# Final-pair tail of the last stage: probability evacuation, residual add and output store spread over other engines

A Trainium2 kernel in raw Bass, reviewed for correctness before it was run.

## The reference

~~~python
import numpy as np
import jax
import jax.numpy as jnp
def _softmax(x, axis=-1):
    return jax.nn.softmax(x, axis=axis)
def _gelu(x):
    return jax.nn.gelu(x, approximate=True)
def _silu(x):
    return jax.nn.silu(x)
def _sigmoid(x):
    return jax.nn.sigmoid(x)
def _layernorm(x, axis=-1, eps=1e-05):
    m = jnp.mean(x, axis=axis, keepdims=True)
    v = jnp.var(x, axis=axis, keepdims=True)
    return (x - m) / jnp.sqrt(v + eps)
def _scatter_add(tgt, idx, src, axis=0):
    return tgt.at[idx].add(src)
def _segment_sum(src, seg, n):
    return jax.ops.segment_sum(src, seg, n)
kernel_name = 'mk_vit_tower_d1_tok_img2048_r4_ff6c5d'
def setup_inputs(seed: int=0):
    np.random.seed(seed)
    _w = jnp.asarray
    def _rec_inputs():
        import jax
        import jax.numpy as jnp
        _rk = jax.random.key(seed)
        x = -0.00286756 + 0.998052 * jax.random.normal(jax.random.fold_in(_rk, 1), (16, 192, 64, 2), jnp.float32)
        return x
    x = _rec_inputs()
    def _L0_tok_setup():
        import jax, jax.numpy as jnp
        import numpy as np
        H = 192
        N = 64
        CH = 1
        NSSM = 192
        L_VAL = 512
        key = jax.random.key(seed)
        k_dt, k_C = jax.random.split(key, 2)
        log_dt = np.log(0.001) + jax.random.uniform(k_dt, (H,), dtype=jnp.float32) * (np.log(0.1) - np.log(0.001))
        B_ri = jnp.concatenate([jnp.ones((NSSM, N, 1), jnp.float32), jnp.zeros((NSSM, N, 1), jnp.float32)], axis=-1)
        inv_A_real = jnp.full((NSSM, N), np.log(0.5), dtype=jnp.float32)
        A_imag = jnp.tile(np.pi * jnp.arange(N, dtype=jnp.float32)[None, :], (NSSM, 1))
        C_ri = jax.random.normal(k_C, (CH, H, N, 2), dtype=jnp.float32)
        return {'log_dt': log_dt, 'B_ri': B_ri, 'inv_A_real': inv_A_real, 'A_imag': A_imag, 'C_ri': C_ri, 'L': L_VAL}
    _L0_tok_all = _L0_tok_setup()
    _L0_tok_in = {k: v for k, v in _L0_tok_all.items() if k in ('log_dt', 'B_ri', 'inv_A_real', 'A_imag')}
    del _L0_tok_all
    def _L0_attn_setup():
        import jax, jax.numpy as jnp
        import numpy as np
        H = 8
        DK = 64
        DV = 128
        EPS = 1e-05
        ROPE_BASE = 10000.0
        def _rope(x):
            B, T, h, d = x.shape
            inv_freq = 1.0 / ROPE_BASE ** (jnp.arange(0, d, 2, dtype=jnp.float32) / d)
            t = jnp.arange(T, dtype=jnp.float32)
            freqs = t[:, None] * inv_freq[None, :]
            cos = jnp.cos(freqs)[None, :, None, :]
            sin = jnp.sin(freqs)[None, :, None, :]
            x1, x2 = (x[..., :d // 2], x[..., d // 2:])
            return jnp.concatenate([x1 * cos - x2 * sin, x2 * cos + x1 * sin], axis=-1)
        key = jax.random.key(seed)
        ks = jax.random.split(key, 7)
        hidden = 512
        B, T = (2, 512)
        w = 0.02
        return {'hidden_states': jax.random.normal(ks[0], (B, T, hidden), jnp.float32), 'Wq': jax.random.normal(ks[1], (hidden, H * DK), jnp.float32) * w, 'Wk': jax.random.normal(ks[2], (hidden, H * DK), jnp.float32) * w, 'Wv': jax.random.normal(ks[3], (hidden, H * DV), jnp.float32) * w, 'Wg': jax.random.normal(ks[4], (hidden, H * DV), jnp.float32) * w, 'Wo': jax.random.normal(ks[5], (H * DV, hidden), jnp.float32) * w, 'g_norm_weight': jnp.ones((DV,), jnp.float32)}
    _L0_attn_all = _L0_attn_setup()
    _L0_attn_in = {k: v for k, v in _L0_attn_all.items() if k in ('Wq', 'Wk', 'Wv', 'Wg', 'Wo', 'g_norm_weight')}
    del _L0_attn_all
    def _L0_ffn_setup():
        import jax, jax.numpy as jnp
        import numpy as np
        import math
        N_EMBD = 512
        N_HEAD = 16
        HEAD_DIM = N_EMBD // N_HEAD
        B, T = (2, 512)
        key = jax.random.key(seed)
        k1, k2, k3 = jax.random.split(key, 3)
        x = jax.random.normal(k1, (B, T, N_EMBD), dtype=jnp.float32)
        W_gate = jax.random.normal(k2, (N_HEAD, N_EMBD), dtype=jnp.float32) * 0.02
        W_qkv = jax.random.normal(k3, (3 * N_EMBD, N_EMBD), dtype=jnp.float32) * 0.02
        return {'x': x, 'W_gate': W_gate, 'W_qkv': W_qkv}
    _L0_ffn_all = _L0_ffn_setup()
    _L0_ffn_in = {k: v for k, v in _L0_ffn_all.items() if k in ('W_gate', 'W_qkv')}
    del _L0_ffn_all
    return {'x': x, 'L0_tok_log_dt': _L0_tok_in['log_dt'], 'L0_tok_B_ri': _L0_tok_in['B_ri'], 'L0_tok_inv_A_real': _L0_tok_in['inv_A_real'], 'L0_tok_A_imag': _L0_tok_in['A_imag'], 'L0_attn_Wq': _L0_attn_in['Wq'], 'L0_attn_Wk': _L0_attn_in['Wk'], 'L0_attn_Wv': _L0_attn_in['Wv'], 'L0_attn_Wg': _L0_attn_in['Wg'], 'L0_attn_Wo': _L0_attn_in['Wo'], 'L0_attn_g_norm_weight': _L0_attn_in['g_norm_weight'], 'L0_ffn_W_gate': _L0_ffn_in['W_gate'], 'L0_ffn_W_qkv': _L0_ffn_in['W_qkv']}
def reference(x, L0_tok_log_dt, L0_tok_B_ri, L0_tok_inv_A_real, L0_tok_A_imag, L0_attn_Wq, L0_attn_Wk, L0_attn_Wv, L0_attn_Wg, L0_attn_Wo, L0_attn_g_norm_weight, L0_ffn_W_gate, L0_ffn_W_qkv):
    import jax
    import jax.numpy as jnp
    def _L0_tok_ref(log_dt, B_ri, inv_A_real, A_imag, C_ri, L):
        import jax, jax.numpy as jnp
        import numpy as np
        H = 192
        N = 64
        CH = 1
        NSSM = 192
        L_VAL = 512
        dt = jnp.exp(log_dt)
        A = -jnp.exp(inv_A_real) + 1j * A_imag
        rep = H // A.shape[0]
        A = jnp.tile(A, (rep, 1))
        B = B_ri[..., 0] + 1j * B_ri[..., 1]
        B = jnp.tile(B, (rep, 1))[None]
        C = C_ri[..., 0] + 1j * C_ri[..., 1]
        C = (B[:, None, :, :] * C).reshape(-1, H, N)
        dtA = A * dt[:, None]
        C = C * (jnp.exp(dtA) - 1.0) / A
        ell = jnp.arange(L, dtype=jnp.float32)
        V = jnp.exp(dtA[:, :, None] * ell)
        K = 2.0 * jnp.einsum('chn,hnl->chl', C, V).real
        return K.astype(jnp.float32)
    def _L0_attn_ref(hidden_states, Wq, Wk, Wv, Wg, Wo, g_norm_weight):
        import jax, jax.numpy as jnp
        import numpy as np
        H = 8
        DK = 64
        DV = 128
        EPS = 1e-05
        ROPE_BASE = 10000.0
        def _rope(x):
            B, T, h, d = x.shape
            inv_freq = 1.0 / ROPE_BASE ** (jnp.arange(0, d, 2, dtype=jnp.float32) / d)
            t = jnp.arange(T, dtype=jnp.float32)
            freqs = t[:, None] * inv_freq[None, :]
            cos = jnp.cos(freqs)[None, :, None, :]
            sin = jnp.sin(freqs)[None, :, None, :]
            x1, x2 = (x[..., :d // 2], x[..., d // 2:])
            return jnp.concatenate([x1 * cos - x2 * sin, x2 * cos + x1 * sin], axis=-1)
        B, T, _ = hidden_states.shape
        q = (hidden_states @ Wq).reshape(B, T, H, DK)
        k = (hidden_states @ Wk).reshape(B, T, H, DK)
        v = (hidden_states @ Wv).reshape(B, T, H, DV)
        g = (hidden_states @ Wg).reshape(B, T, H, DV)
        q = _rope(q)
        k = _rope(k)
        gamma = 1.0 - jnp.exp2(-5.0 - jnp.arange(H, dtype=jnp.float32))
        idx = jnp.arange(T)
        diff = idx[:, None] - idx[None, :]
        causal = diff >= 0
        log2g = jnp.log2(gamma)[:, None, None]
        D = jnp.where(causal[None], jnp.exp2(log2g * jnp.where(causal, diff, 0)[None]), 0.0)
        scale = DK ** (-0.5)
        scores = jnp.einsum('bihd,bjhd->bhij', q * scale, k) * D[None]
        o = jnp.einsum('bhij,bjhd->bihd', scores, v)
        rms = jax.lax.rsqrt(jnp.mean(o * o, axis=-1, keepdims=True) + EPS)
        o = o * rms * g_norm_weight
        o = o * (g * jax.nn.sigmoid(g))
        return o.reshape(B, T, H * DV) @ Wo
    def _L0_ffn_ref(x, W_gate, W_qkv):
        import jax, jax.numpy as jnp
        import numpy as np
        import math
        N_EMBD = 512
        N_HEAD = 16
        HEAD_DIM = N_EMBD // N_HEAD
        B, T = (2, 512)
        Bb, Tt, C = x.shape
        H, hd = (N_HEAD, HEAD_DIM)
        gating = jax.nn.softmax(x @ W_gate.T, axis=-1)
        idx = jnp.argmax(gating, axis=-1)
        indicator = jax.nn.one_hot(idx, H, dtype=gating.dtype)
        top1_val = jnp.max(gating, axis=-1, keepdims=True)
        gating_top1 = indicator * top1_val
        qkv = x @ W_qkv.T
        q, k, v = jnp.split(qkv, 3, axis=-1)
        k = k.reshape(Bb, Tt, H, hd)
        v = v.reshape(Bb, Tt, H, hd)
        k_shared = jnp.einsum('bth,bthd->btd', indicator, k)
        v_shared = jnp.einsum('bth,bthd->btd', gating_top1, v)
        q = q.reshape(Bb, Tt, H, hd).transpose(0, 2, 1, 3)
        att = jnp.einsum('bhqd,bkd->bhqk', q, k_shared) * (1.0 / math.sqrt(hd))
        causal = jnp.tril(jnp.ones((Tt, Tt), dtype=bool))
        att = jnp.where(causal[None, None, :, :], att, -jnp.inf)
        att = jax.nn.softmax(att, axis=-1)
        y = jnp.einsum('bhqk,bkd->bhqd', att, v_shared)
        y = y.transpose(0, 2, 1, 3).reshape(Bb, Tt, C)
        return y
    h = _L0_tok_ref(L0_tok_log_dt, L0_tok_B_ri, L0_tok_inv_A_real, L0_tok_A_imag, x, 512)
    h = h + _L0_attn_ref(_layernorm(h, axis=-1), L0_attn_Wq, L0_attn_Wk, L0_attn_Wv, L0_attn_Wg, L0_attn_Wo, L0_attn_g_norm_weight)
    h = h + _L0_ffn_ref(_layernorm(h, axis=-1), L0_ffn_W_gate, L0_ffn_W_qkv)
    return h
_drawn_inputs = setup_inputs
def setup_inputs(seed=0):
    import zlib
    import numpy as np
    out = dict(_drawn_inputs(seed))
    spreads = {'L0_tok_inv_A_real': (-0.6931471824645996, 0.2), 'L0_attn_g_norm_weight': (1.0, 0.2)}
    factors = {}
    for name, (base, spread) in spreads.items():
        noise = np.random.default_rng([zlib.crc32(name.encode()), seed]).standard_normal(out[name].shape)
        drawn = base * np.exp(spread * noise) if base else spread * noise
        out[name] = jnp.asarray(drawn.astype(out[name].dtype))
    for name, factor in factors.items():
        out[name] = (out[name] * factor).astype(out[name].dtype)
    return out
~~~

## The kernel before

This version passed the check below.

Parts that the change does not touch are left out, as marked.

~~~python
from contextlib import ExitStack
from dataclasses import dataclass
import numpy as np
import concourse.bass as bass
from concourse import mybir
F32 = mybir.dt.float32
F32R = mybir.dt.float32r
BF16 = mybir.dt.bfloat16
ALU = mybir.AluOpType
ACT = mybir.ActivationFunctionType
AX = mybir.AxisListType.X
P = 128
BATCH, T, D = 16, 192, 512
NS = 64
PAIRS = BATCH // 2
TP = 2 * T
NT = TP // P
KC = D // P
EPS = 1e-5
UNITS = 4
HCH = 16
NCH = T // HCH
HALF = HCH // 2
NB0, NB1, NA = 16, 8, 4
NL = NB0 + NB1 + NA
AC = NA * BATCH
NU = T // HALF
LEAD = 4
NP = 6
RH, RK, RV = 8, 64, 128
HG = RH // 2
SW = 512
FH, FD = 16, 32
PI = float(np.pi)
INV_2PI = float(np.float32(1.0 / (2.0 * np.pi)))
ROUND = float(1.5 * 2 ** 23)
# ... lines 37 to 39 left out
SCALE_F = float(FD) ** -0.5
# ... lines 41 to 57 left out
class Chain:
    def __init__(self, eng, signal, i):
        self.eng, self.counts, self.i, self.n = eng, signal, i, 0
    def then(self, instruction):
        self.n += 1
        instruction.then_inc(self.counts.sem, 1)
        self.eng.wait_ge(self.counts.sem, self.counts.at(self.i, self.n))
    def done(self):
        assert self.n == self.counts.per, (self.n, self.counts.per)
def bcast(ap, axis, n):
# ... lines 68 to 71 left out
def stage_p(nc, sem, sb, psum, ident, d):
# ... lines 73 to 75 left out
    NTRIG = 2 * HCH * NL
# ... lines 77 to 79 left out
    NBAS = 2 * HALF * NB1 * NB0
# ... lines 81 to 165 left out
    AB = [0, 1]
    RB, XB = 2, 3
    PB = [4, 5, 6, 7]
    WQ, WK, WV, WG = 0, 1, 2, 4
# ... lines 170 to 331 left out
    def vector(dve):
# ... lines 333 to 339 left out
        V = nc.vector
# ... lines 341 to 444 left out
        def gates(u, f):
            dve.wait_ge(tanh.sem, tanh.of(u, f + 1))
            bank = PB[(6 * u[1] + 4 + f) % 4]
            V.scalar_tensor_tensor(gs[:, f], gs[:, f], 1.0, psum[:, bank, :], ALU.add, ALU.mult).then_inc(gated.sem, 1)
        def slot(u):
            if valid(step_of(u, -1)):
# ... lines 451 to 483 left out
    def gpsimd(pool):
        for s in (decayed, xy_ready, xy_chain, m_chain, m_ready, basis_sum, pool_n, rstd, rope_rows):
            s.prime(pool)
        G = nc.gpsimd
# ... lines 488 to 499 left out
        def corners(c):
# ... lines 501 to 511 left out
            G.tensor_tensor(xy[:, q, 0], xyt[:, 0], xyt[:, 1], ALU.add)
            G.tensor_tensor(xy[:, q, 1], xyt[:, 2], xyt[:, 3], ALU.add).then_inc(xy_ready.sem, 1)
            pool.wait_ge(xy_ready.sem, chunk_at(xy_ready, c, 1))
        def moving(u):
# ... lines 516 to 526 left out
            pool.wait_ge(summed.sem, summed.of(step_of(u, -2), 1))
            G.tensor_tensor(m[:, f], mt[:, 0], mt[:, 1], ALU.add).then_inc(m_ready.sem, 1)
        def basis_add(u):
            f = u[1] % 2
            pool.wait_ge(v_ready.sem, v_ready.of(u, 1))
            flat = lambda x: x.rearrange("p h y x -> p (h y x)")
            G.tensor_tensor(flat(pc[:, f]), flat(pc[:, f]), flat(qs[:, f]), ALU.add).then_inc(basis_sum.sem, 1)
        def scales(u):
            q = u[1] % 2
# ... lines 536 to 543 left out
        def rope_add(u, n):
            pool.wait_ge(roped.sem, roped.of(u, n + 1))
            if n == 0:
                pool.wait_ge(qk_store.sem, qk_store.of(step_of(u, -1), 1))
            G.tensor_tensor(rqk[:, n], rt[:, n, 0], rt[:, n, 1], ALU.add).then_inc(rope_rows.sem, 1)
        def slot(u):
            if even(u) and valid(step_of(u, 4)):
# ... lines 551 to 623 left out
    last_unit = {
        "filtered": lambda eng: eng.wait_ge(summed.sem, summed.of(end, 1)),
        "h_evacuated": lambda eng: eng.wait_ge(evac.sem, evac.of(end, 1)),
        "rows_evacuated": lambda eng: eng.wait_ge(rows_out.sem, rows_out.of(end, 1)),
        "x_split": lambda eng: eng.wait_ge(x_low.sem, x_low.of(end, 1)),
        "qk_projected": lambda eng: eng.wait_ge(qk_sum.sem, qk_sum.of(end, 2)),
        "v_projected": lambda eng: eng.wait_ge(v_sum.sem, v_sum.of(end, 2)),
        "projected": lambda eng: eng.wait_ge(g_sum.sem, g_sum.of(end, 2)),
        "v_evacuated": lambda eng, f: eng.wait_ge(v_out.sem, v_out.of(end, f + 1)),
        "gated": lambda eng, f: eng.wait_ge(gated.sem, gated.of(end, f + 1)),
        "h_stored": lambda eng: [eng.wait_ge(s.sem, s.at(0, NU // 2)) for s in h_store],
        "qk_stored": lambda eng: eng.wait_ge(qk_store.sem, qk_store.of(end, 1)),
        "v_stored": lambda eng: eng.wait_ge(v_store.sem, v_store.of(end, 1)),
        "g_stored": lambda eng: eng.wait_ge(g_store.sem, g_store.of(end, 1)),
    }
    return Stage(sync, scalar, vector, gpsimd, tensor), last_unit
def stage_q(nc, sem, sb, psum, ident, d, units):
    NW = 2
# ... lines 642 to 655 left out
    NC_R = SW + 3 * NT * RH
# ... lines 657 to 693 left out
    SB = [0, 1]
    OB = [5, 6]
    TB = [2, 3]
    WB = 7
    QK_BANK = {(0, 0): 0, (0, 1): 1, (1, 0): 1, (1, 1): 0, (2, 0): 1, (2, 1): 0}
    Y_BANK = {(0, 1): 0, (1, 1): 1, (2, 1): 0, (0, 0): 1, (1, 0): 0, (2, 0): 1}
    R = T - P
    KEYS = ((slice(0, T), slice(0, T)), (slice(T, 2 * T), slice(T, 2 * T)), (slice(2 * T, SW), slice(P, 2 * P)))
# ... lines 702 to 743 left out
    def sync(sp, f):
        h2 = d["h2"].rearrange("(b t) f -> t b f", t=T)
        def load_h(i, t):
            if i:
                sp.wait_ge(stored[t].sem, stored[t].at(i - 1, 1))
            rows(sp, "h_tok", i, t, hin[:, t], h_in[t])
        def store(i, t):
            sp.wait_ge(residual.sem, residual.at(i, t + 1))
            if t < 2:
                sp.dma_start(h2[0:P, 2 * i + t], hin[:, t]).then_inc(stored[t].sem, 16)
            else:
                for b in range(2):
                    sp.dma_start(h2[P:T, 2 * i + b], hin[b * R:(b + 1) * R, t]).then_inc(stored[t].sem, 16)
        def slot(i, back, ahead):
            if ahead:
# ... lines 759 to 880 left out
    def vector(dve, f):
        for s in (s_mask, y_ready, y_low, residual):
            s.prime(dve)
        V = nc.vector
# ... lines 885 to 907 left out
        def add_h(i, t):
            dve.wait_ge(wo_sum.sem, wo_sum.at(i, t + 1))
            dve.wait_ge(h_in[t].sem, h_in[t].at(i, 1))
            V.tensor_tensor(hin[:, t], psum[:, WB, :], hin[:, t], ALU.add).then_inc(residual.sem, 1)
        def split_weights(n):
            dve.wait_ge(w_high, n + 1)
# ... lines 914 to 960 left out
    def gpsimd(pool, f):
        for s in (pool_q, norm):
            s.prime(pool)
        G = nc.gpsimd
# ... lines 965 to 976 left out
        for i in range(PAIRS):
# ... lines 978 to 980 left out
            for h in range(RH):
                norms(i, h, c)
                if (i, h) == (PAIRS - 1, 5):
                    f["scales"](0)
            c.done()
    def tensor(pe, f):
        for s in (qkt_sum, s_sum, pv_sum, yt_sum, wo_sum):
# ... lines 988 to 1049 left out
        def slot(i, back, ahead):
# ... lines 1051 to 1076 left out
            for m in range(1, 3):
# ... lines 1078 to 1081 left out
                if ahead:
                    if back and m == 1:
                        pe.wait_ge(y_low.sem, y_low.at(i - 1, 5))
                    pe.wait_ge(qkt_out.sem, qkt_out.at(i + 1, 2 if m == 1 else 3))
# ... lines 1086 to 1089 left out
                if ahead:
                    if back and m == 1:
                        pe.wait_ge(y_low.sem, y_low.at(i - 1, 6))
                    pe.wait_ge(qkt_out.sem, qkt_out.at(i + 1, 1 if m == 1 else 4))
# ... lines 1094 to 1145 left out
        last()
    end = PAIRS - 1
    ended = {
        "weights_split": lambda eng: eng.wait_ge(w_low, NW),
        "projected": lambda eng: eng.wait_ge(wo_sum.sem, wo_sum.at(end, NT)),
        "added": lambda eng: eng.wait_ge(residual.sem, residual.at(end, NT)),
        "stored": lambda eng: [eng.wait_ge(s.sem, s.at(end, 1)) for s in stored],
    }
    return Stage(sync, scalar, vector, gpsimd, tensor), prefetch, ended
def stage_f(nc, sem, sb, psum, ident, d, ended):
    NW = 3
    R = T - P
    NH = 4
    HB = 4
    QW = TP + R
    FULL = 2 * FH // HB
    NS_F = FULL + FH // 2
    NV = NT * FH // HB
    NVT = NV // NT
    qs_odd = sb("q_stack_odd", [P, FH, QW], F32R)
    yn = sb("y_normed", [P, 2, FH, FD])
    qhi = sb("q_t_high", [P, KC, TP], F32R)
    qlo = sb("q_t_low", [P, KC, TP], F32R)
    sel = sb("picked_rows", [P, 2, NT, FH, FD])
    pr = sb("probs", [P, 2, 512])
    yT = sb("y_heads_t", [P, FH // HB, P])
    sb("gap_f", [P, 512])
    qs_even = sb("q_stack_even", [P, FH, QW], F32R)
# ... lines 1174 to 1176 left out
    xlo = sb("x2_low", [P, KC, TP], F32R)
    hin = sb("h2_rows", [P, NH, NT, D])
    wq_hi = sb("wfq_high", [P, KC, D], F32R)
    wq_lo = sb("wfq_low", [P, KC, D], F32R)
# ... lines 1181 to 1185 left out
    sm = sb("gate_small", [P, 4, 4])[:, :, 0:NT]
    mx = sb("row_max", [P, 4, HB])
    dsum = sb("den_sums", [P, NT, FH])
    den = sb("den", [P, FH])
# ... lines 1190 to 1196 left out
    raw = sb("raw_f", [P, KC, D])
    pT = raw[:, :, :].rearrange("p q (h n) -> p q h n", h=HB)
    gw = sb("wgate_split", [P, KC, 2, FH], F32R)
    gw_raw = sb("wgate_raw", [P, KC, FH])
# ... lines 1201 to 1208 left out
    ORDER = (1, 0, 2)
# ... lines 1210 to 1214 left out
    half_ready = sem("half_ready_f")
    h_in = [Signal(sem(f"h2_in{q}"), 1, 48) for q in range(NH)]
    mean_var = Signal(sem("mean_var_f"), 1)
    pool_s = Signal(sem("pool_chain_scales"), 3)
# ... lines 1219 to 1245 left out
    kt_out = Signal(sem("k_stack_evacuated"), 1)
    s_sum = Signal(sem("scores_summed_f"), NS_F)
    s_max = Signal(sem("scores_max_negative"), NS_F)
    probs = Signal(sem("probs_ready"), NS_F)
    pt_sum = Signal(sem("probs_transposed"), NS_F)
    pt_out_d = Signal(sem("probs_evacuated_by_dve"), FULL)
    pt_out_a = Signal(sem("probs_evacuated_by_act"), NS_F - FULL)
    y_sum = Signal(sem("y_summed"), NV)
    yt_out = Signal(sem("y_heads_evacuated"), NT)
    yr_sum = Signal(sem("y_rows_transposed"), NT)
    inv = Signal(sem("denominator_inverted"), NT)
    y_norm = Signal(sem("y_normed"), NT)
    added = Signal(sem("y_added"), NT)
    stored = [Signal(sem(f"rows_stored{q}"), 1, 64) for q in range(NH)]
    WQ, WK, WV = 0, 1, 2
    SB = [0, 1, 2]
    PTB = [3, 4]
    YTB = 5
    KTB = 7
    YRB = [7, 7, 6]
    LAST = PAIRS * NS_F
# ... lines 1267 to 1272 left out
    def k_bank(i, t):
        return (7 if i else 0, 6, 7)[t]
    def v_bank(i, t):
        return (6, 6 if i else 0, 6)[t]
    def cols(t):
        return slice((0, 2 * P, P)[t], (0, 2 * P, P)[t] + P)
    def tile_of(n):
        return 0 if n < FULL // 2 else 1 if n < FULL else 2
    def heads_of(n):
        return range(HB * (n % 4), HB * (n % 4) + HB) if n < FULL else range(2 * (n - FULL), 2 * (n - FULL) + 2)
    def keys_of(n):
        return P if n < FULL else T
    def values_after(n):
        return n + 1 if n < FULL else FULL + (n - FULL) // 2 + 1
    def covered(g):
        i, n = divmod(g, NS_F)
        return NV * i + values_after(n)
    def pt_signal(g):
        i, n = divmod(g, NS_F)
        return (pt_out_d, pt_out_d.at(i, n + 1)) if n < FULL else (pt_out_a, pt_out_a.at(i, n - FULL + 1))
    def steps(step):
        for i in range(PAIRS):
            for n in range(NS_F):
                step(i, n, i > 0, i + 1 < PAIRS, i + 2 < PAIRS)
    def sync(sp):
        for s in (*h_in, *stored, q_stacked, v_swapped):
            s.prime(sp)
        h2 = d["h2"].rearrange("(b t) f -> t b f", t=T)
        out = d["out"].rearrange("(b t) f -> t b f", t=T)
        def load_h(i):
            if i >= NH:
                sp.wait_ge(stored[i % NH].sem, stored[i % NH].at(i // NH - 1, 1))
            s, h = h_in[i % NH], hin[:, i % NH]
            sp.dma_start(h[:, 0:2], h2[0:P, 2 * i:2 * i + 2]).then_inc(s.sem, 16)
            sp.dma_start(h[0:R, 2], h2[P:T, 2 * i]).then_inc(s.sem, 16)
            sp.dma_start(h[R:P, 2], h2[P:T, 2 * i + 1]).then_inc(s.sem, 16)
        def store(i, t):
            sp.wait_ge(added.sem, added.at(i, t + 1))
            s, h = stored[i % NH], hin[:, i % NH, t]
            if t < 2:
                sp.dma_start(out[0:P, 2 * i + t], h).then_inc(s.sem, 16)
            else:
                sp.dma_start(out[P:T, 2 * i], h[0:R]).then_inc(s.sem, 16)
                sp.dma_start(out[P:T, 2 * i + 1], h[R:P]).then_inc(s.sem, 16)
        def q_stack(i):
            sp.wait_ge(q_low.sem, q_low.at(i, KC))
            sp.wait_ge(s_sum.sem, s_sum.at(i - 1, 0))
            for s in range(4):
                src = (qhi, qhi, qlo, qlo)[s]
                for h in range(4):
                    for b in range(2):
                        sp.dma_start(qsT[i % 2][s * FD:(s + 1) * FD, h:FH:4, b * 2 * P:b * 2 * P + T].bitcast(F32),
                                     src[h * FD:(h + 1) * FD, :, b * T:(b + 1) * T].bitcast(F32)
                                     ).then_inc(q_stacked.sem, 16)
        def v_swap(i):
            sp.wait_ge(v_ready.sem, v_ready.at(i, 1))
            sp.wait_ge(y_sum.sem, y_sum.at(i - 1, 0))
            sp.dma_start(vs[0:R, i % 2], vx[R:P, i % 2, 2]).then_inc(v_swapped.sem, 16)
            sp.dma_start(vs[R:P, i % 2], vx[0:R, i % 2, 2]).then_inc(v_swapped.sem, 16)
        def constants():
            sp.dma_start(gw_raw[:, :, :].rearrange("p k n -> p (k n)"), d["w_gate"]).then_inc(const_in, 16)
            sp.dma_start(desc[:, :], d["consts_f"]).then_inc(const_in, 16)
            sp.dma_start(maskb[:, :], d["mask_f"]).then_inc(const_in, 16)
            sp.dma_start(identb[:, :], d["ident_b"]).then_inc(const_in, 16)
        def weight(n):
            if n:
                sp.wait_ge(w_low, 2 * n)
            sp.dma_start(raw[:, :, :], d["w_f"][2 + ORDER[n]]).then_inc(w_in[n], 16)
# ... lines 1341 to 1344 left out
        def rest():
            for i in range(PAIRS):
                if i:
                    store(i - 1, 2)
                    if i + 3 == PAIRS - 1:
                        ended["stored"](sp)
                    if i + 3 < PAIRS:
                        load_h(i + 3)
# ... lines 1353 to 1358 left out
            store(PAIRS - 1, 2)
            for i in range(PAIRS - NH, PAIRS):
                sp.wait_ge(stored[i % NH].sem, stored[i % NH].at(i // NH, 1))
        return {"constants": constants, "weight": weight, "rows": load_h, "run": run}
    def scalar(act):
        for s in (normed, x_high, lg_exp, q_high, kt_out, probs, pt_out_a, yt_out):
            s.prime(act)
        def norm(i, t):
            act.wait_ge(rstd.sem, rstd.at(i, 1))
            act.wait_ge(x_sum.sem, x_sum.at(i, t - 1 if t >= 2 else 0))
            nc.scalar.activation(x2[:, t % 2], hin[:, i % NH, t], ACT.Identity, scale=rs[:, 2, t:t + 1],
                                 bias=rs[:, 3, t:t + 1]).then_inc(normed.sem, 1)
        def x_split(i, t):
# ... lines 1372 to 1389 left out
        def exps(g):
            i, n = divmod(g, NS_F)
            t, heads, w = tile_of(n), heads_of(n), keys_of(n)
            act.wait_ge(s_max.sem, s_max.at(0, g + 1))
            act.wait_ge(pt_sum.sem, pt_sum.at(0, g - 1))
            act.wait_ge(y_norm.sem, y_norm.at(i - 1, t + 1))
            for x, h in enumerate(heads):
                c = slice(x * w, (x + 1) * w)
                last = nc.scalar.activation(pr[:, g % 2, c], psum[:, SB[g % 3], c], ACT.Exp,
                                            bias=mx[:, g % 3, x:x + 1], accum_out=dsum[:, t, h:h + 1])
            last.then_inc(probs.sem, 1)
        def pt_evac(g):
            act.wait_ge(pt_sum.sem, pt_sum.at(0, g + 1))
            act.wait_ge(y_sum.sem, y_sum.at(0, covered(g - 4)))
            nc.scalar.activation(pT[:, g % 4, 0:3].rearrange("p h n -> p (h n)"), psum[:, PTB[g % 2], 0:3 * P], ACT.Copy
                                 ).then_inc(pt_out_a.sem, 1)
        def y_evac(i, t):
            act.wait_ge(y_sum.sem, y_sum.at(i, (t + 1) * NVT))
            act.wait_ge(yr_sum.sem, yr_sum.at(i, t))
            nc.scalar.activation(yT[:, :, :].rearrange("p c n -> p (c n)"), psum[:, YTB, :], ACT.Copy
                                 ).then_inc(yt_out.sem, 1)
        def step(i, n, back, ahead, beyond):
            g = NS_F * i + n
            if g + 1 < LAST:
                exps(g + 1)
            if ahead:
                if n < KC:
                    q_split(i + 1, n)
                if n == 1:
                    logits_exp(i + 1)
                if n == 12:
                    kt_evac(i + 1)
            if beyond:
                if n in (9, 10):
                    norm(i + 2, n - 9)
                if n in (11, 13, 14):
                    x_split(i + 2, n // 2 - 5 if n < 14 else 2)
                if n == 12:
                    norm(i + 2, 2)
            if n >= FULL:
                pt_evac(g)
            if n == 0 and back:
                y_evac(i - 1, 2)
            if n in (5, 9):
                y_evac(i, n // 4 - 1)
        def gate_weight():
            act.wait_ge(const_in, 64)
            nc.scalar.activation(gw[:, :, 0], gw_raw[:, :, :], ACT.Copy).then_inc(gw_split, 1)
        def weight(n):
            act.wait_ge(w_in[n], 16)
            if n == 1:
                ended["weights_split"](act)
            nc.scalar.activation(w_hi[ORDER[n]][:, :, :], raw[:, :, :], ACT.Copy).then_inc(w_high, 1)
        def run():
            logits_exp(0)
            q_split(0, 0)
            q_split(0, 1)
            weight(2)
            q_split(0, 2)
            q_split(0, 3)
            norm(1, 0)
            norm(1, 1)
            x_split(1, 0)
            norm(1, 2)
            x_split(1, 1)
            kt_evac(0)
            x_split(1, 2)
            ended["stored"](act)
            exps(0)
            steps(step)
            y_evac(PAIRS - 1, 2)
        return {"gate_weight": gate_weight, "weight": weight, "norm": norm, "x_split": x_split, "run": run}
    def vector(dve):
        for s in (mean_var, x_low, dve_f, dve_g, lg_read, lg_less, gate_inv, q_low, k_picked, v_picked, k_stacked,
                  s_max, pt_out_d, inv, y_norm):
            s.prime(dve)
        V = nc.vector
        flat = lambda x: x.rearrange("p k n -> p (k n)")
        def gate_weight():
            dve.wait_ge(gw_split, 1)
            V.tensor_tensor(gw[:, :, 1], gw_raw[:, :, :], gw[:, :, 0].bitcast(F32), ALU.subtract).then_inc(gw_split, 1)
        def weight(n, part):
            dve.wait_ge(w_high, n + 1)
            k = slice(part * KC // 2, (part + 1) * KC // 2)
            V.tensor_tensor(flat(w_lo[ORDER[n]][:, k]), flat(raw[:, k]), flat(w_hi[ORDER[n]][:, k].bitcast(F32)),
                            ALU.subtract).then_inc(w_low, 1)
        def row_stats(i):
            dve.wait_ge(h_in[i % NH].sem, h_in[i % NH].at(i // NH, 1))
            dve.wait_ge(rstd.sem, rstd.at(i - 1, 1))
            for t in range(NT):
                V.bn_stats(stats[:, t], hin[:, i % NH, t])
            dve.drain()
            for t in range(NT):
                last = V.bn_aggr(mv[:, t], stats[:, t])
            last.then_inc(mean_var.sem, 1)
        def x_split(i, t):
# ... lines 1486 to 1488 left out
        def choose(i):
# ... lines 1490 to 1492 left out
            c.then(V.tensor_copy(lg[:, 3], both[:, :, 0]))
            V.tensor_tensor(lg[:, 0], lg[:, 3], both[:, :, 1], ALU.add).then_inc(lg_read.sem, 1)
            dve.wait_ge(lg_read.sem, lg_read.at(i, 1))
            c.then(V.reduce_max(sm[:, 0], lg[:, 0], AX))
# ... lines 1497 to 1502 left out
            c.then(V.tensor_scalar(lg[:, 3], lg[:, 2], 0.0, None, ALU.is_equal))
            c.done()
        def gate(i):
            c = Chain(dve, dve_g, i)
# ... lines 1507 to 1510 left out
            dve.sem_inc(gate_inv.sem, 1)
            c.done()
        def q_split(i, c):
            dve.wait_ge(q_high.sem, q_high.at(i, c + 1))
            V.scalar_tensor_tensor(qlo[:, c], psum[:, q_bank(i, c), 0:TP], SCALE_F, qhi[:, c].bitcast(F32), ALU.mult,
                                   ALU.subtract).then_inc(q_low.sem, 1)
        def pick(i, x, t):
            total, out, ready = ((k_sum, k_picked, k_ready), (v_sum, v_picked, v_ready))[x]
            dve.wait_ge(total.sem, total.at(i, t + 1))
            dve.wait_ge(ready.sem, ready.at(i, 0))
            V.tensor_tensor(sel[:, x, t], psum[:, (k_bank, v_bank)[x](i, t), :].rearrange("p (h f) -> p h f", h=FH),
                            bcast(lg[:, 3, t], 2, FD), ALU.mult).then_inc(out.sem, 1)
        def k_stack(i):
            dve.wait_ge(k_ready.sem, k_ready.at(i, 1))
            dve.wait_ge(kt_sum.sem, kt_sum.at(i, 0))
            k = bcast(sel[:, 0, :, 0], 2, 2)
            V.tensor_copy(ks[:, :, 0:4:2], k)
            dve.drain()
            V.tensor_tensor(ks[:, :, 1:4:2], k, ks[:, :, 0:4:2].bitcast(F32), ALU.subtract).then_inc(k_stacked.sem, 1)
        def row_max(g):
            n = g % NS_F
            nh, w = len(heads_of(n)), keys_of(n)
            dve.wait_ge(s_sum.sem, s_sum.at(0, g + 1))
            dve.wait_ge(probs.sem, probs.at(0, g - 2))
            V.reduce_max(mx[:, g % 3, 0:nh], psum[:, SB[g % 3], 0:nh * w].rearrange("p (h n) -> p h n", h=nh), AX,
                         negate=True).then_inc(s_max.sem, 1)
        def pt_evac(g):
            dve.wait_ge(pt_sum.sem, pt_sum.at(0, g + 1))
            if g >= 4:
                dve.wait_ge(y_sum.sem, y_sum.at(0, covered(g - 4)))
            V.tensor_copy(pT[:, g % 4].rearrange("p h n -> p (h n)"), psum[:, PTB[g % 2], :]).then_inc(pt_out_d.sem, 1)
        def normalise(i, t):
            dve.wait_ge(y_norm.sem, y_norm.at(i, t))
            dve.wait_ge(yr_sum.sem, yr_sum.at(i, t + 1))
            V.reciprocal(den[:, :], dsum[:, t]).then_inc(inv.sem, 1)
            dve.wait_ge(inv.sem, inv.at(i, t + 1))
            dve.wait_ge(added.sem, added.at(i, t - 1))
            V.tensor_tensor(yn[:, (NT * i + t) % 2], psum[:, YRB[t], :].rearrange("p (h f) -> p h f", h=FH),
                            bcast(den[:, :], 2, FD), ALU.mult).then_inc(y_norm.sem, 1)
        def step(i, n, back, ahead, beyond):
            g = NS_F * i + n
            if g + 2 < LAST:
                row_max(g + 2)
            if n < FULL:
                pt_evac(g)
            if n == 3 and back:
                if ahead:
                    q_split(i + 1, 3)
                normalise(i - 1, 2)
            elif n < KC and ahead:
                if n == 0:
                    choose(i + 1)
                q_split(i + 1, n)
            if n == 6:
                normalise(i, 0)
            if n == 10:
                if ahead:
                    pick(i + 1, 1, 0)
                normalise(i, 1)
            if ahead:
                if n == 4:
                    gate(i + 1)
                if n == 5:
                    pick(i + 1, 0, 0)
                if n == 7:
                    pick(i + 1, 0, 1)
                if n == 8:
                    pick(i + 1, 0, 2)
# ... lines 1579 to 1585 left out
                if n == 7:
                    row_stats(i + 2)
                if n in (11, 13, 14):
                    x_split(i + 2, n // 2 - 5 if n < 14 else 2)
        def run():
            q_split(0, 1)
            weight(2, 0)
            q_split(0, 2)
            weight(2, 1)
            q_split(0, 3)
            gate(0)
            for t in range(NT):
                pick(0, 0, t)
            pick(0, 1, 0)
            x_split(1, 0)
            pick(0, 1, 1)
            k_stack(0)
            x_split(1, 1)
            pick(0, 1, 2)
            x_split(1, 2)
            row_max(0)
            row_max(1)
            steps(step)
            normalise(PAIRS - 1, 2)
        return {"gate_weight": gate_weight, "weight": weight, "row_stats": row_stats, "x_split": x_split,
                "choose": choose, "q_split": q_split, "run": run}
    def gpsimd(pool):
        for s in (pool_s, pool_k, pool_v, rstd, k_ready, v_ready, added):
            s.prime(pool)
        G = nc.gpsimd
        def constants():
            G.memset(half, -0.5)
            G.memset(eps, EPS)
            G.memset(minus, -1.0).then_inc(half_ready, 1)
            pool.wait_ge(half_ready, 1)
        def scales(i):
            c = Chain(pool, pool_s, i)
            pool.wait_ge(mean_var.sem, mean_var.at(i, 1))
            pool.wait_ge(normed.sem, normed.at(i, 0))
            c.then(G.tensor_tensor(rs[:, 0], mv[:, :, 1], eps, ALU.add))
            c.then(G.tensor_tensor(rs[:, 2], rs[:, 0], half, ALU.pow))
            c.then(G.tensor_tensor(rs[:, 1], mv[:, :, 0], minus, ALU.mult))
            G.tensor_tensor(rs[:, 3], rs[:, 1], rs[:, 2], ALU.mult).then_inc(rstd.sem, 1)
        def fold(x, n):
            return G.tensor_tensor(sel[:, x, :, 0:n], sel[:, x, :, 0:n], sel[:, x, :, n:2 * n], ALU.add)
        def k_shared(i):
            c = Chain(pool, pool_k, i)
            pool.wait_ge(k_picked.sem, k_picked.at(i, NT))
            for n in (8, 4, 2):
                c.then(fold(0, n))
            fold(0, 1).then_inc(k_ready.sem, 1)
        def v_shared(i):
# ... lines 1638 to 1644 left out
            G.tensor_tensor(vx[:, i % 2], sel[:, 1, :, 0], bcast(sm[:, 3], 2, FD), ALU.mult).then_inc(v_ready.sem, 1)
        def add_rows(i, t):
            pool.wait_ge(y_norm.sem, y_norm.at(i, t + 1))
            h = hin[:, i % NH, t]
            G.tensor_tensor(h, h, yn[:, (NT * i + t) % 2].rearrange("p h f -> p (h f)"), ALU.add
                            ).then_inc(added.sem, 1)
        def run():
            scales(1)
            ended["projected"](pool)
            for q in qsT:
                G.memset(q[:, :, T:2 * P].bitcast(F32), 0.0).then_inc(half_ready, 1)
            k_shared(0)
            v_shared(0)
            for i in range(PAIRS):
                if i:
                    add_rows(i - 1, 2)
                add_rows(i, 0)
                if i + 2 < PAIRS:
                    scales(i + 2)
                if i + 1 < PAIRS:
                    k_shared(i + 1)
                add_rows(i, 1)
                if i + 1 < PAIRS:
                    v_shared(i + 1)
            add_rows(PAIRS - 1, 2)
        return {"constants": constants, "scales": scales, "run": run}
    def tensor(pe):
        for s in (x_sum, lg_sum, q_sum, k_sum, v_sum, kt_sum, s_sum, pt_sum, y_sum, yr_sum):
            s.prime(pe)
        mm = nc.tensor.matmul
        def x_transposes(i, t):
            pe.wait_ge(normed.sem, normed.at(i, t + 1))
            for k in range(KC):
                last = nc.tensor.transpose(psum[:, xt_bank(i, t), k * P:(k + 1) * P], x2[:, t % 2, k * P:(k + 1) * P],
                                           ident[:, :])
            last.then_inc(x_sum.sem, 1)
        def logits(i):
            pe.wait_ge(gw_split, 2)
            pe.wait_ge(x_low.sem, x_low.at(i, NT))
            for t in range(NT):
                ts, o = cols(t), t * 2 * FH
                for k in range(KC):
                    mm(psum[:, lg_bank(i), o:o + 2 * FH], xhi[:, k, ts], gw[:, k].rearrange("p s f -> p (s f)"),
                       start=k == 0, stop=False, skip_group_check=True)
                    last = mm(psum[:, lg_bank(i), o:o + FH], xlo[:, k, ts], gw[:, k, 0], start=False, stop=k == KC - 1,
                              skip_group_check=True)
            last.then_inc(lg_sum.sem, 1)
        def q_proj(i, c):
            if i == 0:
# ... lines 1694 to 1709 left out
        ALL, FORE, REST = slice(0, KC), slice(0, KC // 2), slice(KC // 2, KC)
# ... lines 1711 to 1717 left out
        def scores(g):
            i, n = divmod(g, NS_F)
            t, heads = tile_of(n), heads_of(n)
            if n == 0:
                pe.wait_ge(half_ready, 3)
                pe.wait_ge(kt_out.sem, kt_out.at(i, 1))
                pe.wait_ge(q_stacked.sem, q_stacked.at(i, 1))
            pe.wait_ge(probs.sem, probs.at(0, g - 2))
            bank = psum[:, SB[g % 3], 0:len(heads) * keys_of(n)].rearrange("p (h n) -> p h n", h=len(heads))
            if t < 2:
# ... lines 1728 to 1740 left out
        def p_transposes(g):
            n = g % NS_F
            pe.wait_ge(probs.sem, probs.at(0, g + 1))
            if g >= 2:
                out, done = pt_signal(g - 2)
                pe.wait_ge(out.sem, done)
            bank = psum[:, PTB[g % 2], :].rearrange("p (h n) -> p h n", h=HB)
            for x in range(HB if n < FULL else 3):
                last = nc.tensor.transpose(bank[:, x], pr[:, g % 2, x * P:(x + 1) * P], ident[:, :])
            last.then_inc(pt_sum.sem, 1)
        def values(i, j):
# ... lines 1752 to 1756 left out
            if j == 2 * NVT:
                pe.wait_ge(v_swapped.sem, v_swapped.at(i, 1))
            g = NS_F * i + (j if t < 2 else FULL + 2 * cc)
            out, done = pt_signal(g if t < 2 else g + 1)
            pe.wait_ge(out.sem, done)
            y = lambda h: psum[h * FD:(h + 1) * FD, YTB, cc * P:(cc + 1) * P]
            if t < 2:
                for h in range(HB):
                    last = mm(y(h), vx[:, i % 2, t], pT[:, g % 4, h], start=True, stop=True)
            else:
                for b in range(2):
                    c = slice(b * R, (b + 1) * R)
                    for h in range(HB):
                        mm(y(h)[:, c], vx[:, i % 2, b], pT[:, (g + h // 2) % 4, 2 * (h % 2), c], start=True, stop=False)
                    for h in range(HB):
                        r = slice(R * (h % 2), R * (h % 2) + R)
                        tail = vx[r, i % 2, 2] if h % 2 == b else vs[r, i % 2]
                        last = mm(y(h)[:, c], tail, pT[r, (g + h // 2) % 4, 1, c], start=False, stop=True)
            last.then_inc(y_sum.sem, 1)
        def y_rows(i, t):
            pe.wait_ge(yt_out.sem, yt_out.at(i, t + 1))
            for c in range(FH // HB):
                last = nc.tensor.transpose(psum[:, YRB[t], c * P:(c + 1) * P], yT[:, c], ident[:, :])
            last.then_inc(yr_sum.sem, 1)
        def side(i, n, back, ahead, beyond):
            j = i + 1
            if ahead:
# ... lines 1784 to 1789 left out
                if n in (2, 3):
                    pe.wait_ge(q_low.sem, q_low.at(j, n - 1))
                    q_proj(j, n)
            if n == 3 and back:
                if ahead:
                    pe.wait_ge(q_low.sem, q_low.at(j, 3))
                y_rows(i - 1, 2)
            if ahead:
# ... lines 1798 to 1802 left out
                if n == 6:
                    if back:
                        pe.wait_ge(y_norm.sem, y_norm.at(i - 1, 3))
                    else:
                        pe.wait_ge(q_low.sem, q_low.at(j, 3))
# ... lines 1808 to 1812 left out
            if ahead:
                if n == 7:
                    kv_proj(j, WK, 1, REST)
                if n == 8:
                    pe.wait_ge(y_norm.sem, y_norm.at(i, 1))
                    kv_proj(j, WK, 2, ALL)
                if n == 9:
# ... lines 1820 to 1823 left out
            if n == 10:
                if ahead:
                    pe.wait_ge(k_picked.sem, k_picked.at(j, 3))
                else:
                    pe.wait_ge(y_norm.sem, y_norm.at(i, 1))
                y_rows(i, 1)
            if ahead:
                if n == 11:
                    pe.wait_ge(v_picked.sem, v_picked.at(j, 1))
                    kv_proj(j, WV, 1, FORE)
                    pe.wait_ge(y_norm.sem, y_norm.at(i, 2))
                    if beyond:
                        x_transposes(i + 2, 0)
# ... lines 1837 to 1852 left out
        def step(i, n, back, ahead, beyond):
            g = NS_F * i + n
            if g + 2 < LAST:
                scores(g + 2)
            side(i, n, back, ahead, beyond)
            p_transposes(g)
            if n == 0 and back:
                values(i - 1, NV - 1)
            if 2 <= n < 10:
                values(i, n - 2)
            if n in (10, 12, 14):
                values(i, n // 2 + 3)
            if n == 15 and beyond:
                logits(i + 2)
        def run():
            q_proj(0, 1)
            pe.wait_ge(q_low.sem, q_low.at(0, 1))
            q_proj(0, 2)
            ended["added"](pe)
            q_proj(0, 3)
            kv_proj(0, WK, 0, ALL)
# ... lines 1874 to 1900 left out
def program(nc, d):
    with ExitStack() as outer:
        def sem(name):
            return outer.enter_context(nc.semaphore(name))
        def scope(stack):
            def sb(name, shape, dt=F32):
                return stack.enter_context(nc.sbuf_tensor(name, shape, dt))
            return sb
        ident = scope(outer)("ident", [P, P])
        psum = outer.enter_context(nc.psum_tensor("psum", [P, 8, 512], F32))
# ... lines 1911 to 1973 left out
def kernel(**inputs):
# ... lines 1975 to 1999 left out
    for name, a in arrays.items():
        given["in_" + name] = np.ascontiguousarray(a)
        d[name] = nc.dram_tensor("in_" + name, a.shape, mybir.dt.from_np(a.dtype), kind="ExternalInput").ap()
    for name, n in (("h_tok", D), ("qk", 2 * D), ("v", RH * RV), ("g", RH * RV)):
        d[name] = nc.dram_tensor(name, (NU, P, n), F32, kind="Internal").ap()
    d["h2"] = nc.dram_tensor("h2", (BATCH * T, D), F32, kind="Internal").ap()
    d["out"] = nc.dram_tensor("out_rows", (BATCH * T, D), F32, kind="ExternalOutput").ap()
# ... lines 2007 to 2010 left out
~~~

## The change

The change shortens the drain at the end of the feed-forward stage, where the last pair has no following pair to overlap with. In that pair the Vector engine takes over the evacuations of the transposed probabilities that the Scalar engine did. It also inverts the last denominator before the last row transposes arrive, and it adds the final tile to the residual rows itself instead of handing it to GpSimd. The last store is split so that the Sync and Scalar queues each issue half of the 64-row pieces.

~~~diff
--- before.py
+++ after.py
@@ -1293,13 +1293,13 @@
     def steps(step):
         for i in range(PAIRS):
             for n in range(NS_F):
                 step(i, n, i > 0, i + 1 < PAIRS, i + 2 < PAIRS)
+    out = d["out"].rearrange("(b t) f -> t b f", t=T)
     def sync(sp):
         for s in (*h_in, *stored, q_stacked, v_swapped):
             s.prime(sp)
         h2 = d["h2"].rearrange("(b t) f -> t b f", t=T)
-        out = d["out"].rearrange("(b t) f -> t b f", t=T)
         def load_h(i):
             if i >= NH:
                 sp.wait_ge(stored[i % NH].sem, stored[i % NH].at(i // NH - 1, 1))
             s, h = h_in[i % NH], hin[:, i % NH]
@@ -1312,9 +1312,10 @@
             if t < 2:
                 sp.dma_start(out[0:P, 2 * i + t], h).then_inc(s.sem, 16)
             else:
                 sp.dma_start(out[P:T, 2 * i], h[0:R]).then_inc(s.sem, 16)
-                sp.dma_start(out[P:T, 2 * i + 1], h[R:P]).then_inc(s.sem, 16)
+                if i + 1 < PAIRS:
+                    sp.dma_start(out[P:T, 2 * i + 1], h[R:P]).then_inc(s.sem, 16)
         def q_stack(i):
             sp.wait_ge(q_low.sem, q_low.at(i, KC))
             sp.wait_ge(s_sum.sem, s_sum.at(i - 1, 0))
             for s in range(4):
@@ -1425,9 +1426,9 @@
                 if n in (11, 13, 14):
                     x_split(i + 2, n // 2 - 5 if n < 14 else 2)
                 if n == 12:
                     norm(i + 2, 2)
-            if n >= FULL:
+            if n >= FULL and ahead:
                 pt_evac(g)
             if n == 0 and back:
                 y_evac(i - 1, 2)
             if n in (5, 9):
@@ -1457,8 +1458,11 @@
             ended["stored"](act)
             exps(0)
             steps(step)
             y_evac(PAIRS - 1, 2)
+            end = PAIRS - 1
+            act.wait_ge(added.sem, added.at(end, NT))
+            nc.scalar.dma_start(out[P:T, 2 * end + 1], hin[R:P, end % NH, 2]).then_inc(stored[end % NH].sem, 16)
         return {"gate_weight": gate_weight, "weight": weight, "norm": norm, "x_split": x_split, "run": run}
     def vector(dve):
         for s in (mean_var, x_low, dve_f, dve_g, lg_read, lg_less, gate_inv, q_low, k_picked, v_picked, k_stacked,
                   s_max, pt_out_d, inv, y_norm):
@@ -1537,22 +1541,28 @@
         def pt_evac(g):
             dve.wait_ge(pt_sum.sem, pt_sum.at(0, g + 1))
             if g >= 4:
                 dve.wait_ge(y_sum.sem, y_sum.at(0, covered(g - 4)))
-            V.tensor_copy(pT[:, g % 4].rearrange("p h n -> p (h n)"), psum[:, PTB[g % 2], :]).then_inc(pt_out_d.sem, 1)
+            done, h = (pt_out_d, HB) if g % NS_F < FULL else (pt_out_a, 3)
+            V.tensor_copy(pT[:, g % 4, 0:h].rearrange("p h n -> p (h n)"), psum[:, PTB[g % 2], 0:h * P]
+                          ).then_inc(done.sem, 1)
         def normalise(i, t):
             dve.wait_ge(y_norm.sem, y_norm.at(i, t))
-            dve.wait_ge(yr_sum.sem, yr_sum.at(i, t + 1))
+            if (i, t) != (PAIRS - 1, 2):
+                dve.wait_ge(yr_sum.sem, yr_sum.at(i, t + 1))
+            dve.wait_ge(probs.sem, probs.at(i, FULL // 2 * (t + 1) if t < 2 else NS_F))
             V.reciprocal(den[:, :], dsum[:, t]).then_inc(inv.sem, 1)
+            if (i, t) == (PAIRS - 1, 2):
+                dve.wait_ge(yr_sum.sem, yr_sum.at(i, t + 1))
             dve.wait_ge(inv.sem, inv.at(i, t + 1))
             dve.wait_ge(added.sem, added.at(i, t - 1))
             V.tensor_tensor(yn[:, (NT * i + t) % 2], psum[:, YRB[t], :].rearrange("p (h f) -> p h f", h=FH),
                             bcast(den[:, :], 2, FD), ALU.mult).then_inc(y_norm.sem, 1)
         def step(i, n, back, ahead, beyond):
             g = NS_F * i + n
             if g + 2 < LAST:
                 row_max(g + 2)
-            if n < FULL:
+            if n < FULL or not ahead:
                 pt_evac(g)
             if n == 3 and back:
                 if ahead:
                     q_split(i + 1, 3)
@@ -1606,8 +1616,12 @@
             row_max(0)
             row_max(1)
             steps(step)
             normalise(PAIRS - 1, 2)
+            end = PAIRS - 1
+            dve.wait_ge(y_norm.sem, y_norm.at(end, NT))
+            h = hin[:, end % NH, 2]
+            V.tensor_tensor(h, h, yn[:, (NT * end + 2) % 2].rearrange("p h f -> p (h f)"), ALU.add).then_inc(added.sem, 1)
         return {"gate_weight": gate_weight, "weight": weight, "row_stats": row_stats, "x_split": x_split,
                 "choose": choose, "q_split": q_split, "run": run}
     def gpsimd(pool):
         for s in (pool_s, pool_k, pool_v, rstd, k_ready, v_ready, added):
@@ -1665,9 +1679,8 @@
                     k_shared(i + 1)
                 add_rows(i, 1)
                 if i + 1 < PAIRS:
                     v_shared(i + 1)
-            add_rows(PAIRS - 1, 2)
         return {"constants": constants, "scales": scales, "run": run}
     def tensor(pe):
         for s in (x_sum, lg_sum, q_sum, k_sum, v_sum, kt_sum, s_sum, pt_sum, y_sum, yr_sum):
             s.prime(pe)
~~~

## The check

The check is the build for the chip, then a run in the instruction-level simulator with its race detector on. The run must end, and the outputs must be finite and agree with the reference within bounds. The ways it can end:

A. it passes
B. a data race: two accesses to the same memory (SBUF, PSUM or DRAM) that nothing orders, a PSUM bank conflict among them
C. a semaphore race: a wait that different increments can meet, or an increment or clear that is not ordered with a wait and can change what the wait sees
D. deadlock or hang: instructions wait on each other for ever, whether the build finds the cycle, the simulator stops, or the run times out
E. NaN or inf turns up in an output or on the way
F. wrong values: finite, but they differ from the reference by more than the check allows
G. a read of memory that was never written or still holds another tile's data, or an access out of bounds
H. the build refuses the kernel: no space, an operand or instruction that the hardware rules do not allow, or a check of the builder such as low-precision accumulation
I. the chip stops the program with an error

## The review, before the run

Constants: `PAIRS` = 8, `NT` = 3, `FULL` = 8, `NS_F` = 16, `NV` = 12, `NH` = 4. The last pair is i = 7, and its rows live in `hin[:, 3]`. `Signal` is not shown. Its uses suggest that `at(i, n)` is a cumulative count and that `prime` adds one round at the start.

**`added` (least trust).** Until now only GpSimd incremented it, so its program order fixed which tile each count meant. Now GpSimd gives the counts for (7,0) and (7,1), and the Vector engine gives the third in `run`, with `.then_inc(added.sem, 1)`.

- The last `normalise(7, 2)` waits for `added.at(i, t - 1)`, which is `at(7, 1)`. That proves only that `add_rows(7, 0)` is done.
- The wait on `y_norm.at(end, NT)` is on the Vector engine's own signal.
- `add_rows(7, 1)` starts at `y_norm.at(7, 2)` and then raises only `added`. GpSimd does nothing after it, and no other semaphore reports its end to the Vector engine.
- So the (7,1) increment from GpSimd and the (7,2) increment from Vector are unordered.
- `store(7, 1)` on Sync waits for `added.at(7, 2)`, two counts in this round. GpSimd (7,0) plus GpSimd (7,1) satisfies it, and so does GpSimd (7,0) plus Vector (7,2). In the second case the DMA reads `hin[:, 3, 1]` while GpSimd may still be adding into it.

Ordinary timing favours GpSimd, because steps 11 to 15 and the last row transposes lie between. That is not an ordering. A wait for `added.at(end, 2)` before the Vector add would close it. The waits for `at(7, 3)` on Sync and Scalar need all three counts and are sound. `at(7, 1)` is also sound, since Vector increments only after it.

**`pt_out_a`.** It also changes producer. The last Scalar increment is g = 111, count `at(6, 8)`. PE waits for that in `p_transposes(113)` through `pt_signal(g - 2)`. Vector's first increment, at g = 120, follows `pt_sum` for g = 120. All Scalar increments therefore precede all Vector ones. Safe.

**`pT` reuse and progress.** At n = 12 Vector waits for `covered(8 of pair 7)`, value 9 in the round. `values(7, 8)` supplies it at PE step 10, and that needs the evacuation of n = 9. At n = 14 it needs 10, which `values(7, 9)` gives at PE step 12 after evacuation 11. `row_max(g + 2)` comes first in each step and needs only `scores(g + 2)`, which PE issues at the start of its step g. At n = 10, `normalise(7, 1)` needs `y_rows(7, 1)`, which PE issues before `p_transposes(10)`. No cycle.

**PSUM banks 3 and 4.** PE writes three 128-column blocks for n >= 8, and Vector reads `0:h * P` with h = 3. PE reuses the bank only after `pt_signal(g - 2)`. No unwritten column is read.

**`dsum`, `den`.** The hoisted reciprocal follows `probs.at(7, 16)`, after every `accum_out` of the pair. For t = 0 and 1 the counts 4 and 8 are right. `y_norm.at(i, t)` protects the previous read of `den`. The `yr_sum` wait still precedes the PSUM read.

**`yn`.** (7,2) uses slot 1, last read by `add_rows(7, 0)` and covered by `added.at(7, 1)`. (7,1) uses slot 0, which is not written again.

**`stored[3]`.** Pair 7 still contributes 4 × 16 = 64: three DMAs from Sync and one from Scalar. Sync's closing wait needs all of them. The Scalar DMA is issued long after `load_h(7)` consumed the previous round.

**Shapes and scope.** `hin[R:P, 3, 2]` and `out[P:T, 15]` are both 64 × 512. `out` moved to the enclosing function, and the inner functions that assign `out` shadow it locally. The arithmetic is the same fp32 add, so numerics are unchanged.

The likely report is a semaphore race on `added`. A detector that looks only at memory would name `hin[:, 3, 1]` instead, and one that trusts the observed order would pass it.

Chances: A 0.19, B 0.07, C 0.68, D 0.02, E 0.005, F 0.01, G 0.005, H 0.015, I 0.005.

Forecast: C

## The result

The version failed with a semaphore race.

~~~text
SemaphoreRace: DVE (I-6722) increments semaphore 234:y_added from 27 to 28 and is not ordered after SP (I-965)'s wait for it >= 27, which can be met by Pool (I-8293) (incremented it to 27) and also by this update: on hardware the wait may pass after either.
~~~

## The repair

A later version passed the same check. Against the failing version:

~~~diff
--- before.py
+++ after.py
@@ -1613,18 +1613,19 @@
             x_split(1, 1)
             pick(0, 1, 2)
             x_split(1, 2)
             row_max(0)
             row_max(1)
             steps(step)
             normalise(PAIRS - 1, 2)
             end = PAIRS - 1
             dve.wait_ge(y_norm.sem, y_norm.at(end, NT))
+            dve.wait_ge(added.sem, added.at(end, 2))
             h = hin[:, end % NH, 2]
             V.tensor_tensor(h, h, yn[:, (NT * end + 2) % 2].rearrange("p h f -> p (h f)"), ALU.add).then_inc(added.sem, 1)
         return {"gate_weight": gate_weight, "weight": weight, "row_stats": row_stats, "x_split": x_split,
                 "choose": choose, "q_split": q_split, "run": run}
     def gpsimd(pool):
         for s in (pool_s, pool_k, pool_v, rstd, k_ready, v_ready, added):
             s.prime(pool)
         G = nc.gpsimd
         def constants():
~~~

## Why

**The fault.** The last residual add of the last pair moved from GpSimd (Pool) to the Vector engine (DVE), and with it the last increment of `added`. The new line in `vector`'s `run` ends in `ALU.add).then_inc(added.sem, 1)`, and the line `add_rows(PAIRS - 1, 2)` was deleted from `gpsimd`. One counter now has two producers, and nothing orders the second producer's increment after the first producer's last one.

**The numbers.** GpSimd's loop runs `add_rows(i, 0)` and `add_rows(i, 1)` for eight pairs, and `add_rows(i - 1, 2)` for seven. That is 16 + 7 = 23 increments. The Vector engine adds one, which makes 24. The message has DVE go "from 27 to 28", so the count starts at 4. That start is inferred from the message, because the body of `Signal` is left out. GpSimd's 23rd increment, for (7,1), then brings the count to 27. SP's wait for 27 is therefore `added.at(7, 2)` in `store(7, 1)`.

**Why both increments can meet that wait.** After `add_rows(7, 0)` the count is 26. Two increments are then outstanding: GpSimd's for (7,1) and DVE's for (7,2). Among the waits that DVE passes before its add are these two:

- In `normalise(7, 2)`, `dve.wait_ge(added.sem, added.at(i, t - 1))` is a wait for `at(7, 1)`, or 26. It proves only (7,0).
- `dve.wait_ge(y_norm.sem, y_norm.at(end, NT))` waits for DVE's own signal.

`add_rows(7, 1)` raises nothing but `added`, so nothing else tells DVE that it has ended. If DVE came first, its increment would take 26 to 27 and release `store(7, 1)`. That store could then read `hin[:, 3, 1]` while GpSimd is still adding into it. In the simulated run GpSimd came first, as "incremented it to 27" says, and the checker reported the other order as possible.

**The repair.** It adds one line before the add: `dve.wait_ge(added.sem, added.at(end, 2))`. DVE has not incremented yet at that point, so 27 can come only from all 23 GpSimd increments. DVE's increment can then only be 27 to 28, and SP's wait for 27 can only be met by GpSimd. This is a real cure, since it orders (7,1)'s add before the increment that could stand in for it. It cannot block: `add_rows(7, 1)` needs `y_norm.at(7, 2)`, which DVE raises in `normalise(7, 1)`, earlier in its own code.

**Not involved.** The repair leaves these as they were, and the repaired version passed:

- the move of the `pt_out_a` increments to DVE in the last pair;
- the earlier reciprocal and its new `probs` wait;
- the split of the last store between the Sync and Scalar queues;
- the move of `out` to the enclosing function.

Both waits for `at(7, 3)`, in `store(7, 2)` and in `scalar`'s `run`, need all 24 increments and were sound before the repair.

**Not settled.** No run shows the bad order taking place, nor wrong output values.

## On a chip

It could do harm: if GpSimd is late, `store(7, 1)` may send rows of `hin[:, 3, 1]` to `out[0:P, 15]` before their last add, and those output rows would be wrong with no error. This rests on the code and on the Trainium skill's page "Trainium Architecture — The Big Picture", which says that engines run in parallel and synchronise only through semaphores. The simulated run had GpSimd first, so how likely the bad order is on hardware is not shown.

## The review in hindsight

The forecast was right, and so was the cause. The deciding step was to ask what each DVE wait before the add proves. The review found that `added.at(i, t - 1)` "proves only that `add_rows(7, 0)` is done", and that GpSimd's (7,1) add raises no other semaphore. It then took the wait in `store(7, 1)` and listed the two sets of increments that satisfy it, which is what the tool reported. The fix it offered, a wait for `added.at(end, 2)` before the Vector add, is the line the repair adds.

It also kept another counter with a changed producer apart. For `pt_out_a` it traced a chain through PE from Scalar's last increment to Vector's first, and the repaired version passed with that part as it was.

One detail was off. The review supposed that `prime` adds one round, which for `added` would be 3 and would put `at(7, 2)` at 26. The message's 27 and 28 imply a start of 4. `Signal` is left out above, and the argument did not depend on the offset.

## What to carry to other kernels

When a change moves some increments of a counting semaphore to another engine, the old producer's program order no longer says which event each count stands for. For each wait on that semaphore, list every set of increments that can reach its value. Where a set other than the intended one can reach it, check whether the new producer has a wait that proves the old producer's earlier increments have happened, either on the same semaphore or through a chain of others. A run in which the increments arrive in the intended order does not show that they must.
